# A change to a kernel

A Trainium2 kernel in raw Bass. Each change is traced through the code before it is run; then its result is given, and at the end why.

## The inputs

The reference program's inputs, by name, type and shape:

~~~text
x: float32 [2, 2048, 512]
ctx_1024: float32 [2, 77, 512]
mask_BxS2_ff1: float32 [2, 77]
g_xattn: float32 [2]
g_ffn: float32 [2]
L0_xattn_Wq: float32 [512, 512]
L0_xattn_bq: float32 [512]
L0_xattn_Wk: float32 [512, 512]
L0_xattn_bk: float32 [512]
L0_xattn_Wv: float32 [512, 512]
L0_xattn_bv: float32 [512]
L0_xattn_Wo: float32 [512, 512]
L0_xattn_bo: float32 [512]
L0_ffn_rhs: float32 [512, 512]
L1_xattn_Wq: float32 [1024, 512]
L1_xattn_Wk: float32 [1024, 512]
L1_xattn_Wv: float32 [1024, 512]
L1_xattn_Wo: float32 [512, 1024]
L1_xattn_bo: float32 [512]
L1_ffn_prototypes: float32 [32, 512]
L1_ffn_B: float32 [32, 16, 512]
L1_ffn_A: float32 [32, 512, 16]
L1_ffn_bias: float32 [32, 512]
L1_ffn_temp: float32 []
~~~

## The kernel

This version passes the check below. Parts that the changes do not touch are left out, as marked.

~~~python
from contextlib import ExitStack
import concourse.bass as bass
from concourse import mybir
P = 128
D = 512
FT = D // P
B, T = 2, 2048
TILES = B * T // P
PER_B = T // P
HEADS = 16
KEYS = 77
HK = HEADS * KEYS
# ... lines 13 to 15 left out
PROTOS, RANK = 32, 16
# ... lines 17 to 24 left out
QSC = 2.0 ** -19
OSC = 2.0 ** -14
HS = 2.0 ** 6
WTS = 2.0 ** 5
SLOTS = 6
# ... lines 30 to 32 left out
AX = mybir.AxisListType.X
# ... lines 34 to 38 left out
def build(nc, x, ctx_in, mask, g_xattn, g_ffn, Wq0, bq0, Wk0, bk0, Wv0, bv0, Wo0, bo0, rhs,
          Wq1, Wk1, Wv1, Wo1, bo1, protos, Bw, Aw, biasw, temp, out):
    with ExitStack() as ctx:
        def sb(name, shape, dt=F32):
            return ctx.enter_context(nc.sbuf_tensor(name, shape, dt))
        def sem(name):
            return ctx.enter_context(nc.semaphore(name))
        PS = ctx.enter_context(nc.psum_tensor("PS", [P, 8, 512], F32))
# ... lines 47 to 89 left out
        rests = [None, arena(HK), None]
# ... lines 91 to 101 left out
        rests[2] = arena(D)
# ... lines 103 to 111 left out
        WT = f32kf[:, 2048:2048 + 2 * D].rearrange("p (u f n) -> p u f n", u=2, f=FT)
# ... lines 113 to 129 left out
        rests[0] = f32kf[:, FT * D + kw + vw:FT * D + kw + vw + HK]
# ... lines 131 to 143 left out
        praw = f32kf[:, 7424:7424 + D]
        ident = sb("ident", [P, P])
        sel16 = sb("sel16", [P, P], BF16)
        ones32 = sb("ones32", [P, P])
        e80 = sb("e80", [P, P])
        iota32 = sb("iota32", [P, PROTOS])
        gates = sb("gates", [P, 4])
        tinv = sb("tinv", [P, 1])
        magic = sb("magic", [P, 2])
        half = sb("half", [P, 2])
        mone = sb("mone", [P, 1])
        bias_q = sb("bias_q", [P, 3, 4])
        mk = sb("mk", [P, B, KEYS])
        amx = sb("amx", [P, 6, 8])
        amr = sb("amr", [P, 6, 8])
        amxe = sb("amxe", [P, 4])
        amre = sb("amre", [P, 4])
        sc = sb("sc", [P, 16])
        st = sb("st", [P, 2, 2, 6])
        mv = sb("mv", [P, 2, 2, 2])
        rstd = sb("rstd", [P, 2, 2, 3])
        mx = sb("mx", [P, 2, HEADS])
        smx = sb("smx", [P, 2, 3, HEADS])
        lsb = sb("lsb", [P, 2, 4])
        rt = sb("rt", [P, 2, PROTOS])
        m8 = sb("m8", [P, 8])
        i8 = sb("i8", [P, 8], U32)
        rw = sb("rw", [P, 16])
        x2 = sb("x2", [P, 2])
        oh = sb("oh", [P, 2, PROTOS])
        wt = sb("wt", [P, PROTOS])
        tg = sb("tg", [P, 8])
        def scores_bank(k):
            return PS[:, S_BANK + k, 0:BANK_HEADS[k] * KEYS]
        def by_head(ap):
            return ap.rearrange("p (h k) -> p h k", k=KEYS)
        def scores_parts():
            two = PS[:, S_BANK:S_BANK + 2, 0:6 * KEYS].rearrange("p b (h k) -> p b h k", k=KEYS)
            return [(two, slice(0, 12 * KEYS), slice(0, 12), (2, 6)),
                    (by_head(PS[:, S_BANK + 2, 0:4 * KEYS]), slice(12 * KEYS, HK), slice(12, 16), (4,))]
        def cut(ap, shape):
            return ap.rearrange("p (a b) -> p a b", a=shape[0]) if len(shape) == 2 else ap
        KBlk = [KB.rearrange("p (j b k) -> p j b k", j=tiles_of(l), b=B) for l in range(2)]
        VBlk = VB.rearrange("p (j c) -> p j c", j=8)
        VTl = VT.rearrange("p (j b k) -> p j b k", j=8, b=B)
        s_const = sem("consts_made")
        s_constv = sem("scalar_inputs_used")
        s_x = [sem(f"x_loaded_in_{name}_steps") for name in ("even", "odd")]
        s_hi = sem("weights0_hi")
        s_v_turned = sem("values0_turned")
        s_v_hi = sem("values0_hi")
        s_v_lo = sem("values0_lo")
        s_small = sem("small_inputs_loaded")
        s_ctx = sem("context_loaded")
        s_slot = [sem(f"chunk_slot{i}_loaded") for i in range(SLOTS)]
        s_wq = sem("wq_loaded")
        s_early = sem("experts_loaded")
        s_praw = sem("prototypes_loaded")
        s_bo = sem("bo_loaded")
        s_zero = sem("setup_zeroed")
        s_pad = sem("probs_padded")
        s_cT_ps = sem("context_turned")
        s_cT = sem("context_turned_copied")
        s_turn = sem("chunk_turned")
        s_turned = sem("chunk_turned_copied")
        s_kv_ps = sem("kv_projected")
        s_kv = sem("kv_copied")
        s_am = sem("absmax_per_partition")
        s_amr = sem("absmax_over_partitions")
        s_ame = sem("expert_absmax_per_partition")
        s_amre = sem("expert_absmax_over_partitions")
        s_sc = sem("scales_step")
        s_scale = sem("scales_ready")
        s_escale = sem("expert_scales_ready")
        s_kf_ps = sem("folded_keys_product")
        s_kfh = sem("folded_keys_hi")
        s_kfl = sem("folded_keys_lo")
        s_vb = sem("value_window_filled")
        s_vw_ps = sem("folded_values_product")
        s_vwh = sem("folded_values_hi")
# ... lines 224 to 229 stand in the diff
        s_rq = sem("rhs_step")
        s_pr_ps = sem("prototypes_turned")
        s_pr = sem("prototypes_step")
        s_p2_ps = sem("prototype_norms")
        s_dw = sem("expert_weights_hi")
        s_dwl = sem("expert_weights_lo")
        s_gate = sem("gates_ready")
        L = {}
        for name in ("stats", "mean_var", "var_eps", "rstd", "ln", "ln_hi", "ln_lo", "x_T", "scores", "max",
                     "shifted", "exp", "sum", "inv_sum", "probs", "probs_hi", "probs_lo", "p_T_hi", "p_T_lo", "attn_out",
                     "x_attn", "f_stats", "f_mean_var", "f_var_eps", "f_rstd", "f_ln", "absmax", "lhs_scale",
                     "lhs_inv", "quant", "quant_int", "q_T", "ffn0_out", "ffn0_scaled", "x_ffn0",
                     "q", "q_hi", "q_lo", "pv", "pv_hi", "pv_lo", "scaled_inv", "ln_bias", "f_ln_bias", "quant_scaled", "quant_round", "ffn0_col",
                     "sq_sum", "d_hi", "d_lo", "d_T", "hidden", "dots", "dist_a", "dist_b", "best", "best_at",
                     "route", "gap", "gap_exp", "weighted", "h_hi", "w_hi", "h_lo", "w_lo", "h_T", "ffn1_out",
                     "x_ffn1", "stored"):
            L[name] = sem(name)
        def chunk_list(layer):
            n = tiles_of(layer)
            by_rows = ((Wk0, Wv0, Wq0), (Wk1, Wv1))[layer]
            wo = (Wo0, Wo1)[layer]
            src = [w[P * j:P * j + P, :] for w in by_rows for j in range(n)]
            src += [wo[:, P * j:P * j + P].rearrange("(q p) c -> p q c", p=P) for j in range(n)]
            return src
        chunks0 = 4 * tiles_of(0)
        n_exp = 2 * FT
        first_kv = 2 * tiles_of(0)
        first_link = 9
        units = B * FT
        x_first = 4
        VALUE_BANKS = 5
        LN_AT = B * ROWT - 5
        def values_bank(v):
            return 8 - VALUE_BANKS + v % VALUE_BANKS
        x_rows = x.rearrange("b (t p) d -> p (b t) d", p=P)
        def setup0():
            J, hpt = tiles_of(0), per_tile(0)
            dhd = P // hpt
            chunks = chunk_list(0)
            n_kv = 2 * J
            with nc.Block() as block:
                @block.sync
                def _(sp):
                    sp.dma_start(craw[0:KEYS], ctx_in.rearrange("b k d -> k b d")).then_inc(s_ctx, 16)
                    for c, src in enumerate(chunks):
                        if c >= SLOTS:
                            sp.wait_ge(s_turn, c - SLOTS + 1)
                        dst = ring[:, c % SLOTS, :]
                        if c >= n_kv + J:
                            dst = dst.rearrange("p (q c) -> p q c", q=FT)
                        sp.dma_start(dst, src).then_inc(s_slot[c % SLOTS], 16)
                        if c in (n_kv + J - 1, len(chunks) - 1):
                            k = c // (len(chunks) - 1)
                            tiles = slice(x_first * k, x_first * k + x_first)
                            sp.dma_start(X[:, tiles, :], x_rows[:, tiles, :]).then_inc(s_x[k], 16)
                    sp.dma_start(rraw, rhs.rearrange("(f p) o -> p f o", p=P)).then_inc(s_rhs, 16)
                    sp.wait_ge(L["ln_lo"], 1)
                    sp.dma_start_transpose(xT.rearrange("p w f t -> p (w f) t"),
                                           xs.rearrange("p w d -> p (w d)")).then_inc(L["x_T"], 16)
                @block.gpsimd
                def _(pool):
                    pool.memset(ident[:], 0.0).then_inc(s_const, 1)
                    pool.memset(e80[:], 0.0).then_inc(s_const, 1)
                    pool.memset(sel16[:], 0.0).then_inc(s_const, 1)
                    pool.wait_ge(s_const, 3)
                    pool.affine_select(out=ident[:], in_=ident[:], compare_op=ALU.not_equal, fill=1.0, base=0,
                                       pattern=[[-1, P]], channel_multiplier=1)
                    pool.affine_select(out=e80[:], in_=e80[:], compare_op=ALU.not_equal, fill=1.0,
                                       base=-(HK % P), pattern=[[1, P]], channel_multiplier=P).then_inc(s_const, 1)
                    pool.memset(amx[:], 0.0)
                    pool.memset(amxe[:], 0.0)
                    pool.memset(KB, 0.0).then_inc(s_zero, 1)
                    pool.memset(V0, 0.0).then_inc(s_zero, 1)
                    pool.memset(ones32[:], 1.0)
                    pool.memset(magic[:, 0:1], MAGIC)
                    pool.memset(magic[:, 1:2], -MAGIC)
                    pool.memset(half[:, 0:1], -0.5)
                    pool.memset(half[:, 1:2], 0.5)
                    pool.memset(mone[:], -1.0)
                    pool.iota(iota32[:], [[1, PROTOS]], base=0, channel_multiplier=0,
                              allow_small_or_imprecise_dtypes=True).then_inc(s_zero, 1)
                    pool.wait_ge(s_zero, 3)
                    pool.wait_ge(L["mean_var"], 1)
                    pool.tensor_scalar(rstd[:, 0, 0, 0:1], mv[:, 0, 0, 1:2], EPS, None, ALU.add).then_inc(L["var_eps"], 1)
                    pool.wait_ge(L["var_eps"], 1)
                    pool.tensor_tensor(rstd[:, 0, 0, 1:2], rstd[:, 0, 0, 0:1], half[:, 0:1],
                                       ALU.pow).then_inc(L["rstd"], 1)
                    pool.wait_ge(L["rstd"], 1)
                    pool.tensor_scalar(rstd[:, 0, 0, 2:3], mv[:, 0, 0, 0:1], rstd[:, 0, 0, 1:2], -1.0, ALU.mult,
                                       ALU.mult).then_inc(L["ln_bias"], 1)
                    pool.wait_ge(L["ln_bias"], 1)
                    pool.wait_ge(s_am, 1)
                    pool.partition_all_reduce(amr[:].rearrange("p a b -> p (a b)"), amx[:].rearrange("p a b -> p (a b)"),
                                              P, RMAX).then_inc(s_amr, 1)
                    pool.wait_ge(s_amr, 1)
                    for n in range(2):
                        for item in range(3):
                            row_rest(pool, item, n)
                @block.scalar
                def _(act):
                    act.dma_start(tg[:, 0:2], g_xattn.partition_broadcast(P)).then_inc(s_small, 16)
                    act.dma_start(tg[:, 2:4], g_ffn.partition_broadcast(P)).then_inc(s_small, 16)
                    act.dma_start(tg[:, 4:5], temp.partition_broadcast(P)).then_inc(s_small, 16)
                    act.dma_start(mk[32:33], mask.rearrange("(a b) k -> a b k", a=1)).then_inc(s_small, 16)
                    for k, vec in enumerate((bq0, bk0, bv0)):
                        act.dma_start(bias_q[:, k, :], vec.rearrange("(j p) -> p j", p=P),
                                      allow_slow_non_contiguous=True).then_inc(s_small, 16)
                    act.dma_start(BO, bo0.partition_broadcast(P)).then_inc(s_bo, 16)
                    act.wait_ge(s_small, 16 * 7)
                    act.activation(gates[:], tg[:, 0:4], ACT.Tanh).then_inc(s_gate, 1)
                    act.wait_ge(s_cT_ps, 1)
                    act.copy(cT, PS[:, 0:2, 0:2 * B * KEYS].rearrange("p a (f k) -> p a f k", f=2)).then_inc(s_cT, 1)
                    for c in range(len(chunks)):
                        act.wait_ge(s_turn, c + 1)
                        src = PS[:, G6 + c % 2, :]
                        if 2 <= c < n_kv:
                            act.wait_ge(s_kv_ps, c - 1)
                        if c < n_kv:
                            dst = WT[:, c % 2].rearrange("p f n -> p (f n)")
                        else:
                            dst = WQT0[:, c - n_kv] if c < n_kv + J else WOT0[:, c - n_kv - J]
                        act.copy(dst, src).then_inc(s_turned, 1)
                    act.wait_ge(L["ln_bias"], 1)
                    act.activation(xn, X[:, 0, :], ACT.Identity, bias=rstd[:, 0, 0, 2:3],
                                   scale=rstd[:, 0, 0, 1:2]).then_inc(L["ln"], 1)
                    act.wait_ge(L["ln"], 1)
                    act.activation(xs[:, 0], xn, ACT.Copy, scale=XS).then_inc(L["ln_hi"], 1)
                    act.wait_ge(s_scale, 1)
                    for n, (halves16, raw, k) in enumerate(weights0):
                        act.activation(halves16[:, 0], raw, ACT.Copy, scale=sc[:, k:k + 1]).then_inc(s_hi, 1)
                        if n == 1:
                            for item in range(3):
                                row_piece(act, item, 0)
                    for n, group in enumerate(groups_v):
                        act.wait_ge(s_v_turned, n + 1)
# ... lines 365 to 372 stand in the diff
                def _(pe):
                    def turn(c):
                        pe.wait_ge(s_slot[c % SLOTS], 16 * (c // SLOTS + 1))
                        if c >= 2:
                            pe.wait_ge(s_turned, c - 1)
                        for q in range(FT):
                            mm = pe.transpose(PS[:, G6 + c % 2, P * q:P * q + P], ring[:, c % SLOTS, P * q:P * q + P],
                                              ident[:])
                        mm.then_inc(s_turn, 1)
                    def project(c):
                        pe.wait_ge(s_turned, c + 1)
                        if c >= 2:
                            pe.wait_ge(s_kv, c - 1)
                        for f in range(FT):
                            mm = pe.matmul(PS[:, 4 + c % 2, 0:B * KEYS], WT[:, c % 2, f, :], cT[:, f, :],
                                           start=(f == 0), stop=(f == FT - 1))
                        mm.then_inc(s_kv_ps, 1)
                    pe.wait_ge(s_const, 4)
                    pe.wait_ge(s_ctx, 16)
                    for b in range(B):
                        for f in range(FT):
                            mm = pe.transpose(PS[:, f // 2, B * KEYS * (f % 2) + KEYS * b:B * KEYS * (f % 2) + KEYS * b + KEYS],
                                              craw[0:KEYS, b, P * f:P * f + P], ident[0:KEYS, 0:KEYS])
                    mm.then_inc(s_cT_ps, 1)
                    turn(0)
                    pe.wait_ge(s_cT, 1)
                    for c in range(len(chunks)):
                        if c + 1 < len(chunks):
                            turn(c + 1)
                        if c < n_kv:
                            project(c)
                    pe.wait_ge(s_kv, n_kv)
                    for b in range(B):
                        for p in range(HEADS // 2):
                            j, r = divmod(2 * p, hpt)
                            mm = pe.matmul(PS[:, 3 * b + p // 3, 2 * KEYS * (p % 3):2 * KEYS * (p % 3) + 2 * KEYS],
                                           bias_q[:, 0, j:j + 1].to_broadcast([P, P]),
                                           KBlk[0][:, j, b, KEYS * r:KEYS * r + 2 * KEYS], start=True, stop=True)
                        mm.then_inc(s_row_ps, 1)
                    pe.wait_ge(s_turned, len(chunks))
                    for n, group in enumerate(groups_v):
                        if n >= 2:
                            pe.wait_ge(s_v_lo, n - 1)
                        for m, (b, j, i) in enumerate(group):
                            c = 512 * (FT * b + j) + P * (i - first_row_tile(0, j))
                            mm = pe.transpose(PS[:, G6 + n % 2, P * m:P * m + P], V0[:, c:c + P], ident[:])
                        mm.then_inc(s_v_turned, 1)
                @block.vector
                def _(dve):
                    done = [0]
                    def link(ins):
                        done[0] += 1
                        ins.then_inc(s_sc, 1)
                        dve.wait_ge(s_sc, done[0])
                    def largest(kind, j, src):
                        return dve.tensor_reduce(amx[:, kind, j:j + 1], src, AX, ALU.max, apply_absolute_value=True)
                    def lo_half(n):
                        halves16, raw, k = weights0[n]
                        dve.wait_ge(s_hi, n + 1)
                        dve.scalar_tensor_tensor(halves16[:, 1], raw, sc[:, k:k + 1], halves16[:, 0], ALU.mult,
                                                 ALU.subtract)
                    dve.wait_ge(s_const, 4)
                    for q in range(0, P, 32):
                        dve.memset(sel16[q:q + 1, :], 1.0)
                    dve.wait_ge(s_zero, 2)
                    dve.wait_ge(s_small, 16 * 7)
                    dve.tensor_reduce(amx[:, 5, 0:2], bias_q[:, 1:3, :], AX, ALU.max, apply_absolute_value=True)
                    for c in range(n_kv):
                        dve.wait_ge(s_kv_ps, c + 1)
                        j = c % J
                        src = PS[:, 4 + c % 2, 0:B * KEYS]
                        largest(1 + c // J, j, src)
                        src = src.rearrange("p (b k) -> p b k", b=B)
                        off = 0 if c < J else hpt * KEYS * j - P * first_row_tile(0, j)
                        block_of = KBlk[0] if c < J else V0.rearrange("p (b j c) -> p j b c", b=B, j=J)
                        for r in range(hpt):
                            rows = slice(dhd * r, dhd * r + dhd)
                            ins = dve.tensor_scalar(block_of[rows, j, :, off + KEYS * r:off + KEYS * r + KEYS], src[rows],
                                                    bias_q[rows, 1 + c // J, j:j + 1], None, ALU.add)
                        ins.then_inc(s_kv, 1)
                    dve.wait_ge(s_x[0], 16)
                    dve.bn_stats(st[:, 0, 0, :], X[:, 0, :]).then_inc(L["stats"], 1)
                    dve.wait_ge(L["stats"], 1)
                    dve.bn_aggr(mv[:, 0, 0, :], st[:, 0, 0, :]).then_inc(L["mean_var"], 1)
                    for c in range(2 * J):
                        dve.wait_ge(s_turned, n_kv + c + 1)
                        ins = largest(0, c, WQT0[:, c]) if c < J else largest(3, c - J, WOT0[:, c - J])
                    ins.then_inc(s_am, 1)
                    dve.wait_ge(s_amr, 1)
                    link(dve.tensor_reduce(sc[:, 4:8], amr[:, 0:4], AX, ALU.max))
                    link(dve.tensor_tensor(sc[:, 5:7], sc[:, 5:7], amr[:, 5, 0:2], ALU.add))
                    link(dve.tensor_scalar(sc[:, 4:8], sc[:, 4:8], TINY, None, ALU.max))
                    link(dve.reciprocal(sc[:, 8:12], sc[:, 4:8]))
                    link(dve.tensor_scalar(sc[:, 8:12], sc[:, 8:12], WS, None, ALU.mult))
                    dve.scalar_tensor_tensor(sc[:, 2:3], sc[:, 4:5], float(dhd) ** -0.5 / (XS * QSC * WS * WS), sc[:, 5:6],
                                             ALU.mult, ALU.mult)
                    dve.scalar_tensor_tensor(sc[:, 12:13], sc[:, 8:9], XS * QSC, sc[:, 9:10], ALU.mult, ALU.mult)
                    dve.wait_ge(s_gate, 1)
                    link(dve.scalar_tensor_tensor(sc[:, 3:4], sc[:, 6:7], 1.0 / (PSC * OSC * WS * WS), sc[:, 7:8],
                                                  ALU.mult, ALU.mult))
                    dve.tensor_scalar(sc[:, 3:4], sc[:, 3:4], gates[:, 0:1], None, ALU.mult)
                    dve.scalar_tensor_tensor(sc[:, 13:14], sc[:, 10:11], PSC * OSC, sc[:, 11:12], ALU.mult,
# ... lines 475 to 490 stand in the diff
                    dve.reciprocal(tinv[:], tg[:, 5:6])
        def row_terms(item, rows):
            if item == 2:
                return [(BO[rows], slice(0, D), False)]
            return [(PS[rows, 3 * item:3 * item + 2, 0:6 * KEYS], slice(0, 12 * KEYS), True),
                    (PS[rows, 3 * item + 2, 0:4 * KEYS], slice(12 * KEYS, HK), False)]
        def row_of(item):
            return row[:, item, :] if item < 2 else rowbo
        def halves(ap, two):
            return ap.rearrange("p (a k) -> p a k", a=2) if two else ap
        def row_piece(act, item, n):
            dst = row_of(item)
            rows = slice((0, 64, 96)[n], P)
            if n == 0:
                if item < 2:
                    act.wait_ge(s_row_ps, item + 1)
                else:
# ... lines 508 to 525 stand in the diff
            dst = row_of(item)
            dve.wait_ge(s_row[item], 1)
            if item == 2:
                dve.memset(dst[32:33], 0.0)
            else:
                dve.tensor_scalar(by_head(dst[32:33]), mk[32:33, item:item + 1, :].to_broadcast([1, HEADS, KEYS]),
                                  1.0, NEG, ALU.not_equal, ALU.mult)
        def rhs_absmax(dve):
            dve.wait_ge(s_rhs, 16)
            dve.tensor_reduce(rabs, rraw.rearrange("p f o -> p o f"), AX, ALU.max,
                              apply_absolute_value=True).then_inc(s_rmax, 1)
        def rhs_scales(dve):
            dve.wait_ge(s_rmaxr, 1)
            dve.tensor_scalar(cg, cg, TINY, 1.0 / INT8_MAX, ALU.max, ALU.mult).then_inc(s_rq, 1)
            dve.wait_ge(s_rq, 1)
            dve.reciprocal(rabs, cg).then_inc(s_rq, 1)
            dve.wait_ge(s_rq, 2)
            dve.tensor_scalar(cg, cg, gates[:, 2:3], None, ALU.mult)
            dve.tensor_tensor(rraw, rraw, rabs.unsqueeze(1).to_broadcast([P, FT, D]), ALU.mult).then_inc(s_rq, 1)
        def quantise_rhs(dve):
            dve.wait_ge(s_rq, 3)
            dve.tensor_scalar(rraw, rraw, MAGIC, MAGIC + INT8_MAX, ALU.add, ALU.min).then_inc(s_rq, 1)
            dve.wait_ge(s_rq, 4)
            dve.tensor_scalar(rq, rraw, MAGIC - INT8_MAX, -MAGIC, ALU.max, ALU.add).then_inc(s_rq, 1)
        def setup1():
            J, hpt = tiles_of(1), per_tile(1)
            dhd = P // hpt
            chunks = chunk_list(1)
            n_kv = 2 * J
            l0 = chunks0
            e0 = chunks0
            a0 = e0 + n_exp
            turned_all = a0 + len(chunks)
            kv0 = first_kv
            n0 = TILES
            scaling = float(dhd) ** -0.5
            with nc.Block() as block:
                @block.sync
                def _(sp):
                    sp.dma_start(craw[0:KEYS], ctx_in.rearrange("b k d -> k b d")).then_inc(s_ctx, 16)
                    for c, src in enumerate(chunks):
                        if c >= SLOTS:
                            sp.wait_ge(s_turn, a0 + c - SLOTS + 1)
                        dst = ring[:, (l0 + c) % SLOTS, :]
                        if c >= n_kv:
                            dst = dst.rearrange("p (q c) -> p q c", q=FT)
                        sp.dma_start(dst, src).then_inc(s_slot[(l0 + c) % SLOTS], 16)
                    sp.wait_ge(L["ln_lo"], n0 + 1)
                    sp.dma_start_transpose(xT.rearrange("p w f t -> p (w f) t"),
                                           xs.rearrange("p w d -> p (w d)")).then_inc(L["x_T"], 16)
                @block.gpsimd
                def _(pool):
                    pool.memset(BO, 0.0)
                    pool.memset(KB, 0.0).then_inc(s_zero, 1)
                    pool.memset(VB, 0.0).then_inc(s_zero, 1)
                    pool.wait_ge(s_zero, 5)
                    def fill_window(b, j):
                        off = hpt * KEYS * j - P * first_row_tile(1, j)
                        for r in range(hpt):
                            rows = slice(dhd * r, dhd * r + dhd)
                            last = pool.tensor_copy(VBlk[rows, j, off + KEYS * r:off + KEYS * r + KEYS],
                                                    VTl[rows, j, b, :])
                        last.then_inc(s_vb, 1)
                    for j in range(J):
                        if j == 0:
                            pool.wait_ge(s_ame, 1)
                            pool.partition_all_reduce(amre[:], amxe[:], P, RMAX).then_inc(s_amre, 1)
                            pool.wait_ge(s_amre, 1)
                        pool.wait_ge(s_kv, kv0 + J + j + 1)
                        fill_window(0, j)
                    pool.wait_ge(s_vb, J)
                    for n, kinds in enumerate((slice(0, 2), slice(2, 5))):
                        pool.wait_ge(s_am, n + 2)
                        pool.partition_all_reduce(amr[:, kinds].rearrange("p a b -> p (a b)"),
                                                  amx[:, kinds].rearrange("p a b -> p (a b)"),
                                                  P, RMAX).then_inc(s_amr, 1)
                        pool.wait_ge(s_amr, n + 2)
                    for j in range(J):
                        pool.wait_ge(s_vw_ps, last_row_tile(1, j) + 1)
                        fill_window(1, j)
# ... lines 606 to 615 left out
                def _(act):
                    act.dma_start(praw[0:PROTOS, :], protos).then_inc(s_praw, 16)
                    for c in range(n_exp):
                        act.wait_ge(s_turn, e0 + c + 1)
                        dst = (btf if c < FT else adf)[:, :, P * (c % FT):P * (c % FT) + P]
                        act.copy(dst, PS[:, G6 + c % 2, :].rearrange("p (f n) -> p f n", f=FT)).then_inc(s_turned, 1)
# ... lines 622 to 627 left out
                    act.dma_start(BO[0:1, :], bo1.rearrange("(a d) -> a d", a=1)).then_inc(s_bo, 16)
                    for c in range(len(chunks)):
                        act.wait_ge(s_turn, a0 + c + 1)
                        src = PS[:, G6 + c % 2, :]
                        if c < n_kv:
                            if c >= 2:
                                act.wait_ge(s_kv_ps, kv0 + c - 1)
                            act.copy(WT[:, c % 2].rearrange("p f n -> p (f n)"), src).then_inc(s_turned, 1)
                        else:
                            act.copy(WOT[:, c - n_kv, :], src).then_inc(s_turned, 1)
                        if 10 <= c < 13:
                            if c == 10:
                                act.wait_ge(s_escale, 1)
                            dst, raw, k = ((bt, btf, 8), (ad, adf, 9), (pw, ptf, 10))[c - 10]
                            act.activation(dst[:, 0], raw, ACT.Copy, scale=sc[:, k:k + 1]).then_inc(s_dw, 1)
                        if c == 13:
                            rows = slice(0, 3 * PROTOS)
                            act.activation(bs[rows], bsf[rows], ACT.Copy, scale=sc[rows, 14:15]).then_inc(s_dw, 1)
                    act.wait_ge(s_scale, 2)
                    act.wait_ge(s_dwl, 1)
                    for u in range(units):
# ... lines 649 to 651 left out
                        act.activation(Kf[:, b, 0, f, 0:12 * KEYS].rearrange("p (a k) -> p a k", a=2),
                                       PS[:, k0:k0 + 2, 0:6 * KEYS], ACT.Copy, scale=sc[:, 0:1]).then_inc(s_kfh, 1)
                        act.activation(Kf[:, b, 0, f, 12 * KEYS:HK], PS[:, k0 + 2, 0:4 * KEYS], ACT.Copy,
                                       scale=sc[:, 0:1]).then_inc(s_kfh, 1)
                    act.wait_ge(s_scale, 3)
                    for v in range(B * ROWT):
                        b, i = divmod(v, ROWT)
                        act.wait_ge(s_vw_ps, v + 1)
                        act.activation(Vw[:, b, 0, i, :], PS[:, values_bank(v), :], ACT.Copy,
                                       scale=sc[:, 1:2]).then_inc(s_vwh, 1)
                        if v == LN_AT + 2:
                            act.wait_ge(L["ln_bias"], n0 + 1)
                            act.activation(xn, X[:, 0, :], ACT.Identity, bias=rstd[:, 0, 0, 2:3],
                                           scale=rstd[:, 0, 0, 1:2]).then_inc(L["ln"], 1)
                            act.wait_ge(L["ln"], n0 + 1)
                            act.activation(xs[:, 0], xn, ACT.Copy, scale=XS).then_inc(L["ln_hi"], 1)
                @block.tensor
                def _(pe):
                    def turn(c, src):
                        if a0 + c >= 2:
                            pe.wait_ge(s_turned, a0 + c - 1)
                        for q in range(FT):
                            mm = pe.transpose(PS[:, G6 + c % 2, P * q:P * q + P], src[:, P * q:P * q + P], ident[:])
# ... lines 675 to 727 left out
                    def score_row(b):
# ... lines 729 to 735 left out
                        mm.then_inc(s_row_ps, 1)
                    pe.wait_ge(s_bo, 32)
# ... lines 738 to 753 left out
                def _(dve):
                    done = [first_link]
                    def link(ins):
                        done[0] += 1
                        ins.then_inc(s_sc, 1)
                        dve.wait_ge(s_sc, done[0])
                    def largest(kind, j, src):
                        return dve.tensor_reduce(amx[:, kind, j:j + 1], src, AX, ALU.max, apply_absolute_value=True)
                    dve.wait_ge(s_zero, 4)
                    prototypes(dve)
                    for c in range(n_kv):
                        dve.wait_ge(s_kv_ps, kv0 + c + 1)
                        j = c % J
                        src = PS[:, 4 + c % 2, 0:B * KEYS].rearrange("p (b k) -> p b k", b=B)
                        if c >= J:
                            dst = VTl[:, j]
                            ins = dve.tensor_copy(dst, src)
                        else:
                            for r in range(hpt):
                                rows = slice(dhd * r, dhd * r + dhd)
                                dst = KBlk[1][rows, j, :, KEYS * r:KEYS * r + KEYS]
                                ins = dve.tensor_copy(dst, src[rows])
                        ins.then_inc(s_kv, 1)
# ... lines 777 to 779 left out
                        else:
# ... lines 781 to 783 left out
                            ins = largest(0, j, wqn[:, j, :])
                            if j == J - 1:
                                ins.then_inc(s_am, 1)
# ... lines 787 to 794 left out
                    dve.tensor_scalar(sc[:, 2:3], sc[:, 2:3], scaling / (WS * XS), None, ALU.mult).then_inc(s_scale, 1)
                    for u in range(units):
# ... lines 797 to 810 left out
                        if u == 3:
                            dve.wait_ge(s_bo, 32)
                            dve.tensor_reduce(amx[:, 4, 0:1], BO, AX, ALU.max, apply_absolute_value=True).then_inc(s_am, 1)
                        if u == 5:
# ... lines 815 to 822 left out
                            dve.tensor_scalar(sc[:, 3:4], sc[:, 3:4], 1.0 / (WS * PSC), gates[:, 1:2],
                                              ALU.mult, ALU.mult).then_inc(s_scale, 1)
# ... lines 825 to 842 left out
        def expert_weights(dve, link, c):
            if c in (2, 3, 4, 5):
# ... lines 845 to 849 left out
                ins = dve.tensor_reduce(amxe[0:raw.shape[0], c - 2:c - 1], raw, AX, ALU.max,
                                        apply_absolute_value=True)
                if c == 5:
                    ins.then_inc(s_ame, 1)
# ... lines 854 to 864 left out
            if 12 <= c < 15:
                dst, src, k = ((bt, btf, 8), (ad, adf, 9), (pw, ptf, 10))[c - 12]
                dve.wait_ge(s_dw, c - 11)
                ins = dve.scalar_tensor_tensor(dst[:, 1].rearrange("p f n -> p (f n)"), src.rearrange("p f n -> p (f n)"),
                                               sc[:, k:k + 1], dst[:, 0].rearrange("p f n -> p (f n)"), ALU.mult,
                                               ALU.subtract)
            if c == 15:
                lo = slice(PROTOS, 2 * PROTOS)
# ... lines 873 to 876 left out
        def loop(layer):
# ... lines 878 to 924 left out
            with nc.Block() as block:
                @block.gpsimd
                def _(pool):
# ... lines 928 to 953 left out
                    def route(at):
                        n = [0]
                        def link(ins):
                            n[0] += 1
                            ins.then_inc(L["route"], 1)
# ... lines 959 to 1004 left out
                def _(act):
                    def layernorm(at, k, stage, dst, used):
# ... lines 1007 to 1009 left out
                        act.activation(dst, X[:, at.n, :], ACT.Identity, bias=rstd[:, k, at.u, 2:3],
                                       scale=rstd[:, k, at.u, 1:2]).then_inc(L[stage + "ln"], 1)
                    def ln_hi(at):
                        after(act, "ln", at)
                        after(act, "x_T", at, back=1, per=16)
                        act.activation(xs[:, 0], xn, ACT.Copy, scale=XS).then_inc(L["ln_hi"], 1)
# ... lines 1016 to 1019 left out
                    def exponentials(at):
                        after(act, "shifted", at)
                        act.activation(PROB[at.u], PROB[at.u], ACT.Exp, scale=sc[:, 2:3]).then_inc(L["exp"], 1)
                    def quant_scaled(at):
                        after(act, "lhs_inv", at)
                        after(act, "quant_int", at, back=1)
                        act.activation(xq, xf, ACT.Copy, scale=lsb[:, at.u, 2:3]).then_inc(L["quant_scaled"], 1)
# ... lines 1027 to 1032 left out
                    def q_hi(at):
                        after(act, "scores", at, back=1)
                        after(act, "q", at)
                        act.activation(qT16[:, 0].rearrange("p j t -> p (j t)"), QT, ACT.Copy,
                                       scale=QSC).then_inc(L["q_hi"], 1)
                    def pv_hi(at):
                        after(act, "attn_out", at, back=1)
                        after(act, "pv", at)
                        act.activation(oT16[:, 0].rearrange("p j t -> p (j t)"), OT, ACT.Copy,
                                       scale=OSC).then_inc(L["pv_hi"], 1)
                    def scale_ffn0(at):
                        after(act, "x_ffn0", at, back=1)
                        after(act, "ffn0_out", at)
                        act.activation(dq, FFN0, ACT.Copy, scale=lsb[:, at.u, 1:2]).then_inc(L["ffn0_scaled"], 1)
                    def gap_exp(at):
                        after(act, "gap", at)
                        act.activation(rw[:, 7:8], rw[:, 6:7], ACT.Exp, scale=tinv[:, 0:1]).then_inc(L["gap_exp"], 1)
                    def h_hi(at):
# ... lines 1051 to 1053 left out
                        act.activation(hs[:, 2 * D:2 * D + 2 * PROTOS].rearrange("p (c n) -> p c n", c=2),
                                       wt[:].unsqueeze(1).to_broadcast([P, 2, PROTOS]), ACT.Copy,
                                       scale=WTS).then_inc(L["w_hi"], 1)
                    def d_hi(at):
                        after(act, "f_ln", at)
                        after(act, "d_T", at, back=1, per=16)
                        act.activation(ds[:, 0], xf, ACT.Copy, scale=XS).then_inc(L["d_hi"], 1)
# ... lines 1061 to 1233 left out
                def _(dve):
                    def statistics(at, k, stage, src):
                        if src:
                            after(dve, src, at, alone=True)
# ... lines 1238 to 1254 left out
                    def shift_scores(at):
                        after(dve, "scores", at)
                        for src, cols, heads, shape in scores_parts():
                            ins = dve.tensor_reduce(cut(mx[:, at.u, heads], shape), src, AX, ALU.max)
                        ins.then_inc(L["max"], 1)
                        after(dve, "max", at)
                        after(dve, "probs_lo", at, back=PROB_BUFS)
                        for src, cols, heads, shape in scores_parts():
                            o = PROB[at.u][:, cols]
# ... lines 1264 to 1266 left out
                            ins = dve.tensor_tensor(o, src, m, ALU.subtract)
                        ins.then_inc(L["shifted"], 1)
# ... lines 1269 to 1299 left out
                    def h_lo(at):
# ... lines 1301 to 1303 left out
                        hi, lo = (slice(2 * D + k * PROTOS, 2 * D + (k + 1) * PROTOS) for k in (1, 2))
# ... lines 1305 to 1378 left out
                def _(sp):
                    def turn(out, halves, name):
                        sp.dma_start_transpose(out, halves).then_inc(L[name], 16)
# ... lines 1382 to 1459 left out
~~~

## The check

Each version is built for the chip and then run in the instruction-level simulator with its race detector on. The run must end, and the outputs must be finite and agree with the reference within bounds. A version can fail by a data race, a semaphore race, a deadlock, NaN or inf, wrong values, a read of memory that it has not written, or a refusal by the build. The simulator fills memory that was never written with NaN and refuses most reads of bytes that still belong to an earlier tile. The race detector takes semaphore waits and drains, with what follows from them, as order. Queue order serves between TensorE's matmuls and transposes, except in the row-tile case below; on another engine it does not order a compute instruction's write after an earlier compute instruction's read, whatever the distance. It also counts as data races, when nothing orders them, two engines on one PSUM bank and 32-partition quadrant, reads included; two matmuls from different row tiles of one tiling mode into one bank and quadrant; and two Pool instructions in which different Q7 cores both read or both write the same 16 partitions, the cores being counted from each operand's start partition. A wait on an engine's compute instruction covers its earlier compute instructions. Most reads of SBUF or PSUM bytes last written under another tensor's name are refused, padding included.

## Change 1, to the kernel above

~~~diff
--- before.py
+++ after.py
@@ -224,6 +224,7 @@
         s_vwl = sem("folded_values_lo")
         s_row_ps = sem("score_row_product")
         s_row = [sem(f"row{i}_step") for i in range(3)]
+        s_row_whole = sem("whole_rows")
         s_rhs = sem("rhs_loaded")
         s_rmax = sem("rhs_absmax")
         s_rmaxr = sem("rhs_absmax_over_partitions")
@@ -365,8 +366,8 @@
                         act.activation(V16[:, 0, 4 * n:4 * n + len(group), :].rearrange("p n d -> p (n d)"),
                                        PS[:, G6 + n % 2, 0:P * len(group)], ACT.Copy,
                                        scale=sc[:, 10:11]).then_inc(s_v_hi, 1)
-                    for item in range(3):
-                        row_piece(act, item, 1)
+                        if 2 <= n < 5:
+                            row_piece(act, n - 2, 1)
                     for item in range(3):
                         row_piece(act, item, 2)
                 @block.tensor
@@ -475,16 +476,19 @@
                                              ALU.mult).then_inc(s_scale, 1)
                     dve.wait_ge(L["ln_hi"], 1)
                     dve.scalar_tensor_tensor(xs[:, 1], xn, XS, xs[:, 0], ALU.mult, ALU.subtract).then_inc(L["ln_lo"], 1)
+                    dve.wait_ge(s_scale, 1)
+                    for item in range(3):
+                        row_whole(dve, item)
                     lo_half(0)
                     lo_half(1)
+                    for item in range(3):
+                        row_mask(dve, item)
                     lo_half(2)
                     for n, group in enumerate(groups_v):
                         dve.wait_ge(s_v_hi, n + 1)
                         lo, hi = (V16[:, w, 4 * n:4 * n + len(group), :].rearrange("p n d -> p (n d)") for w in (1, 0))
                         dve.scalar_tensor_tensor(lo, PS[:, G6 + n % 2, 0:P * len(group)], sc[:, 10:11], hi, ALU.mult,
                                                  ALU.subtract).then_inc(s_v_lo, 1)
-                    for item in range(3):
-                        row_mask(dve, item)
                     link(dve.tensor_scalar(tg[:, 5:6], tg[:, 4:5], -1.0, None, ALU.mult))
                     link(dve.tensor_tensor(tg[:, 5:6], tg[:, 5:6], tg[:, 4:5], ALU.max))
                     link(dve.tensor_scalar(tg[:, 5:6], tg[:, 5:6], 0.1, None, ALU.max))
@@ -508,18 +512,25 @@
                     act.wait_ge(s_bo, 16)
                 k = 12 + item // 2
                 for src, cols, two in row_terms(item, rows):
-                    act.activation(halves(dst[:, cols], two), src, ACT.Copy, scale=sc[:, k:k + 1])
-                rows = slice(64, P)
-                for src, cols, two in row_terms(item, rows):
-                    ins = act.activation(halves(rests[item][rows, cols], two), src, ACT.Copy, scale=sc[rows, k:k + 1])
+                    ins = act.activation(halves(dst[:, cols], two), src, ACT.Copy, scale=sc[:, k:k + 1])
             else:
                 act.wait_ge(s_row[item], 2 * n)
                 ins = act.copy(dst[rows], rests[item][rows])
             ins.then_inc(s_row[item], 1)
+        def row_whole(dve, item):
+            rows, k = slice(64, P), 12 + item // 2
+            if item < 2:
+                dve.wait_ge(s_row_ps, item + 1)
+            else:
+                dve.wait_ge(s_bo, 16)
+            for src, cols, two in row_terms(item, rows):
+                ins = dve.tensor_scalar(halves(rests[item][rows, cols], two), src, sc[rows, k:k + 1], None, ALU.mult)
+            ins.then_inc(s_row_whole, 1)
         def row_rest(pool, item, n):
             dst, rest = row_of(item), rests[item]
             rows = slice((64, 96)[n], P)
             pool.wait_ge(s_row[item], 2 * n + 1)
+            pool.wait_ge(s_row_whole, item + 1)
             pool.tensor_tensor(rest[rows], rest[rows], dst[rows], ALU.subtract).then_inc(s_row[item], 1)
             pool.wait_ge(s_row[item], 2 * n + 2)
         def row_mask(dve, item):
~~~

### Trace

1. The diff, hunk by hunk.
 - Semaphores: adds `s_row_whole`.
 - Scalar block: `row_piece(act, n - 2, 1)` moves inside the `groups_v` loop for n = 2, 3, 4. The `row_piece(act, item, 2)` calls stay after it.
 - Vector block: adds a wait on `s_scale` ≥ 1 and `row_whole(dve, item)` for three items before `lo_half(0)`. `row_mask` moves up between `lo_half(1)` and `lo_half(2)`.
 - Helpers: `row_piece` with n = 0 loses its write of `rests[item][64:128]`. The new `row_whole` writes that region on VectorE from PSUM banks 0 to 5 (items 0 and 1) or from `BO` (item 2). `row_rest` gains `pool.wait_ge(s_row_whole, item + 1)`.

2. Who writes `rests` before Pool reads it? Pool computes `rest[rows] - dst[rows]`. For n = 0 it waits `s_row[item]` ≥ 1 (ScalarE wrote `dst`) and `s_row_whole` ≥ item + 1 (VectorE wrote `rests[item]`). The three increments of `s_row_whole` come from one engine, in item order: 1, 2, 3. Value 1 covers item 0, 2 covers item 1 and 3 covers item 2. For n = 1 the rows are 96 to 127, inside 64 to 127, and the wait is already met. Both operands are covered.

3. Are the operands of `row_whole` legal and ready? Item 0 reads `PS[64:128, 0:2, 0:462]` and `PS[64:128, 2, 0:308]`, one tensor input from PSUM, which VectorE may read. The scalar `sc[64:128, 12:13]` is a [64, 1] operand in SBUF, and the output is in SBUF. For the scalar value, `sc[:, 12:13]` and `sc[:, 13:14]` are written by VectorE itself. This same-engine read after write needs a wait or an explicit drain, and `dve.wait_ge(s_scale, 1)` supplies the wait, as `s_scale` is raised by the instruction that writes column 13, after column 12. The scalars are ordered.

4. Is the PSUM data there? PE raises `s_row_ps` after the eight matmuls of each b: b = 0 fills banks 0 to 2, b = 1 banks 3 to 5. `dve.wait_ge(s_row_ps, item + 1)` takes 1 for item 0 and 2 for item 1. While VectorE reads banks 0 to 2, PE may be writing banks 3 to 5, which are different banks. Later PE writes go to the `G6 + n % 2` banks. PE against VectorE is ordered.

5. Does ScalarE read the same banks as VectorE, and what orders the two? `row_piece(act, item, 0)` has `rows = slice((0, 64, 96)[n], P)`, thus 0 to 127. Through `row_terms(item, rows)` it reads `PS[0:128, 3*item:3*item+2, ...]` and bank `3*item + 2`. For item 0 these are banks 0, 1 and 2 in all four quadrants. `row_whole(dve, 0)` reads banks 0, 1 and 2 in quadrants 2 and 3. Item 1 repeats this on banks 3, 4 and 5.

6. The waits on the ScalarE side from `s_scale` on up to that point: `s_scale` ≥ 1, two `weights0` activations with no wait of their own, then `s_row_ps` ≥ item + 1. `s_scale` is raised by VectorE before `row_whole`, so it does not place ScalarE after `row_whole`. No ScalarE line waits on `s_row_whole`. The only waiter is Pool, and ScalarE first waits on Pool at `act.wait_ge(s_row[item], 2 * n)` with n = 1, after all three n = 0 pieces.

7. The waits on the VectorE side from `L["ln_hi"]` on: `L["ln_hi"]` ≥ 1 (raised by ScalarE before its own `s_scale` wait), `s_scale` ≥ 1, `s_row_ps` ≥ 1 and 2, and `s_bo`. The first wait on ScalarE progress past that is `dve.wait_ge(s_hi, n + 1)` in `lo_half(0)`, after `row_whole`. Even `s_hi` = 2 is raised before the pieces. `s_row[item]` ≥ 1 is waited on only in `row_mask`, later still.

8. So both engines are released by the same events, `s_scale` = 1 and `s_row_ps`, and nothing orders either after the other. The Trainium skill's page on PSUM states that ScalarE read with VectorE read on one bank and quadrant raises `PSUM_COLLISION` and spoils the values read. The check counts the pair as a data race, reads included. In the old code both reads were ScalarE instructions, so no pair of engines arose. Item 2 reads `BO` in SBUF from both engines, and two reads there are harmless.

9. Could the two reads be ordered by the matmul groups or by `s_v_turned`? `act.wait_ge(s_v_turned, n + 1)` follows the whole `weights0` loop, and PE waits on `s_v_lo` only from n = 2. Neither lies between the two reads, so the finding of step 8 stands.

10. Does the moved `row_mask` race? It waits `s_row[item]` ≥ 1, which follows the n = 0 write of `dst`, and writes only partition 32. Later pieces write partitions 64 and up, and Pool reads 64 and up. The bytes are disjoint.

11. Is there a cycle? VectorE needs `s_hi` = 2 and then `s_row[item]` = 1, both raised by ScalarE without VectorE's later work. In the `groups_v` loop at n = 2, ScalarE waits `s_row[0]` ≥ 2 from Pool, which needs `s_row_whole` ≥ 1, long raised. VectorE's `s_v_lo` for groups 0 and 1 needs only `s_v_hi`. At n = 4 the wait is `s_row[2]` ≥ 2, and Pool serves items in the order 0, 1, 2, waiting on no later piece. No cycle appears.

12. Do three pieces get issued? The building of `groups_v` is left out. A `group` goes into one bank at P columns each, so it holds at most 4. With D = 512, J = 4 and hpt = 4, windows of 308 rows span 3, 3, 4 and 3 row tiles, 13 per b and 26 in all, so at least 7 groups. Indices 2, 3 and 4 occur.

13. The bytes of `rests[0]` lie in `f32kf`, with offsets left out in part. VectorE now writes them after the same `s_scale` release; what else may sit there is not decided by the printed lines.

14. Weighing: one fault was found, an unordered pair of PSUM reads by ScalarE and VectorE on banks 0 to 2 and again on 3 to 5, quadrants 2 and 3. It rests on missing semaphore order and not on timing, so the race detector should meet it on any schedule in the setup of layer 0. Pool's reads, the mask, the scalars and the waits otherwise close. The forecast is a data race in the form of a PSUM bank conflict.

Verdict before the run: it fails with a data race (chance of passing: 5 in 100).

### Result

The version failed with a data race.

~~~text
PsumBankConflict: PSUM bank conflict (core 0): DVE READ(PS) and the earlier Activation READ(PS) both use PSUM bank 0, partitions 64-95, and nothing orders them: the earlier instruction is Activation instruction #31 and engine DVE is only synchronized with Activation instructions through #28.
Prior Instruction I-202 : ACT Activation wait:S[score_row_product]>=1 out=[dt.bfloat16@ARENA_set+17824:[[30720, 128], [1, 924]]] in=[dt.float32@PS_set:[[4096, 128], [512, 2], [1, 462]], 0, dt.float32@sc_set+12:[[16, 128], [1, 1]], 0] func=ActivationFunctionType.Copy 
Current Instruction I-538 : DVE TensorScalarPtr wait:S[score_row_product]>=1 out=[dt.float32@KF_set+638624:[[9856, 64], [1, 924]]] in=[dt.float32@PS_set+262144:[[4096, 64], [512, 2], [1, 462]], dt.float32@sc_set+1036:[[16, 64], [1, 1]]] op0=AluOpType.mult reverse0=False op1=AluOpType.bypass reverse1=False apply_transpose=False is_tensor_scalar_addr=False is_scalar_tensor_tensor=False is_tensor_tensor_scan=False negate_second_output=False 
~~~

## Trying a fix

Step 8 found this fault: Activation #31 is the item 0 piece, and the DVE read of bank 0, partitions 64-95, belongs to `row_whole`. VectorE must wait on `s_row[item]`, raised by ScalarE's last read of that item; ScalarE then stays free of VectorE.

~~~diff
--- before.py
+++ after.py
@@ -522,4 +522,5 @@
             if item < 2:
                 dve.wait_ge(s_row_ps, item + 1)
+                dve.wait_ge(s_row[item], 1)
             else:
                 dve.wait_ge(s_bo, 16)
~~~

The wait puts both VectorE reads of an item after both ScalarE reads, for banks 0 to 2 and 3 to 5. ScalarE reaches all n = 0 pieces without later VectorE work, so no cycle arises. Pool raises `s_row[item]` to 2 only after `s_row_whole`, thus after the new wait, so its count is safe. The left-out layout behind `rests` remains the main risk, though a small one, as the old code wrote the same bytes. Chance of passing: 90 in 100.

The patched version passed the check.

The run confirms that the wait closes the conflict in the simulator; the patched version was not run on a chip. It cures the fault and keeps VectorE's copies. It gives up the overlap of the two engines' reads within one item. "VectorE must wait" is too strong: ScalarE could wait instead. "ScalarE then stays free of VectorE" holds for the n = 0 pieces; its n = 1 pieces wait, through Pool, on `s_row_whole`.

## Why change 1 failed

The deciding rule is the check's: two engines on one PSUM bank and quadrant need an order, reads included. Before the change ScalarE made both reads, in its own queue, so no pair of engines met there.

A chip can be harmed: the Trainium skill's PSUM page measured ScalarE-read against VectorE-read raising `PSUM_COLLISION` and returning wrong data when the streams overlap. This kernel was not run on one.

The trace in hindsight. The forecast was right, and steps 5 to 8 decided it.

Step 6 has one false remark: "ScalarE first waits on Pool at `act.wait_ge(s_row[item], 2 * n)`". ScalarE already waits on Pool at `act.wait_ge(L["ln_bias"], 1)`. That wait comes before `s_scale`, so it orders nothing here.

Step 4 rested on the value of `G6`, step 12 on `tiles_of` and `groups_v`, and step 13 on the layout of `f32kf`, all left out. The patched version keeps the VectorE write to `rests[0]`, the three moved pieces and the moved `row_mask`. Its pass bears out steps 10 and 11. It settles the doubt of step 13 in the simulator only for the patched order, in which VectorE writes `rests[0]` after `s_row[0]` has reached 1.

To carry over. When some of one engine's PSUM accesses, reads included, move to another engine, look for waits that order each moved access against those left behind in the same bank and quadrant; a shared producer wait releases both together.
